# A change to a kernel

A Trainium2 kernel in Tile for eight cores. Each change is traced through the code before it is run; then its result is given, and at the end why.

## The inputs

From the reference program:

~~~python
kernel_name = 'mk_xattn_seq_d1_seqx_r2_ee4a18'
~~~

The reference program's inputs, by name, type and shape, before any split over the cores:

~~~text
x: bfloat16 [32, 512, 512]
ctx_1024: bfloat16 [32, 77, 512]
L0_xattn_norm_w: bfloat16 [512]
L0_xattn_Wq: bfloat16 [512, 512]
L0_xattn_Wkv: bfloat16 [1024, 512]
L0_xattn_Wo: bfloat16 [512, 512]
~~~

## The kernel

This version passes the check below.

~~~python
import numpy as np
import concourse.bass as bass
import concourse.tile as tile
from concourse import mybir
from concourse.libnrt import (
    PhysicalAddress,
    get_dma_mask_from_physical,
    logical_to_physical_core_id,
)
BF = mybir.dt.bfloat16
F32 = mybir.dt.float32
ALU = mybir.AluOpType
ACT = mybir.ActivationFunctionType
ET = mybir.EngineType
NB = 4
T = 512
D = 512
S = 77
H = 16
HD = 32
G = 4
SCALE = 1.0 / float(np.sqrt(HD))
EPS = 1e-6
def input_shard_spec():
    return {}
def _tables():
    half = HD // 2
    inv = 1.0 / 10000.0 ** (np.arange(half, dtype=np.float64) / half)
    freq = np.concatenate([inv, inv])
    fr = np.tile(freq, 4)
    c = np.arange(T)
    t = 4 * (c % 128) + c // 128
    ang = fr[:, None] * t[None, :]
    kk = np.arange(S)
    angk = fr[:, None] * kk[None, :]
    R = np.zeros((HD, HD))
    for d in range(half):
        R[d, d + half] = -1.0
        R[d + half, d] = 1.0
    Rb = np.kron(np.eye(4), R)
    cols = [
        np.eye(128),
        Rb.T,
        Rb,
        np.ones((128, 32)),
        np.cos(angk),
        np.sin(angk),
        np.cos(ang),
        np.sin(ang),
    ]
    return np.concatenate(cols, axis=1).astype(np.float32)
def kernel(tc: tile.TileContext, ins: dict, outs: list) -> None:
    nc = tc.nc
    x, ctx = ins["x"], ins["ctx_1024"]
    nw, wq, wkv, wo = (ins["L0_xattn_" + n] for n in ("norm_w", "Wq", "Wkv", "Wo"))
    out = outs[0]
    import ml_dtypes
    tab_np = _tables().astype(ml_dtypes.bfloat16)
    tab_d = nc.inline_tensor(tab_np, name="rope_tables")
    NT = tab_np.shape[1]
    pid = nc.sync.partition_id()
    from contextlib import ExitStack
    with ExitStack() as st:
        const = st.enter_context(tc.sbuf_pool(name="const", bufs=1))
        work = st.enter_context(tc.sbuf_pool(name="work", bufs=2))
        ps_s = st.enter_context(tc.psum_pool(name="ps_s", bufs=1))
        ps = st.enter_context(tc.psum_pool(name="ps", bufs=1))
        recv = const.tile([128, 7, NB, 4 * D], BF, name="recv")
        NK = 416 + 2 * S
        tab = const.tile([128, NK], BF, name="tab")
        tabq = const.tile([128, 2 * T], BF, name="tabq")
        ident = tab[:, 0:128]
        RbT = tab[:, 128:256]
        ones = tab[:, 384:416]
        cosk = tab[:, 416 : 416 + S]
        sink = tab[:, 416 + S : 416 + 2 * S]
        cosq = tabq[:, 0:T]
        sinq = tabq[:, T : 2 * T]
        x_sb = const.tile([128, NB, 4, D], BF, name="x_sb")
        ctx_sb = work.tile([S, NB, D], BF, name="ctx_sb", bufs=1)
        nw_sb = const.tile([128, 4], BF, name="nw_sb")
        nwf = const.tile([128, 4], F32, name="nwf")
        ss = const.tile([128, NB, 4], F32, name="ss")
        rr = const.tile([128, NB, 4], F32, name="rr")
        warm = const.tile([128, T], BF, name="warm")
        mhalf = const.tile([128, 4], F32, name="mhalf")
        ctxT = [const.tile([128, 4, S], BF, name=f"ctxT{i}") for i in range(NB)]
        K1 = [const.tile([128, G, S], BF, name=f"K1_{i}") for i in range(NB)]
        K2 = [const.tile([128, G, S], BF, name=f"K2_{i}") for i in range(NB)]
        V = [const.tile([S, D], BF, name=f"V{b}") for b in range(NB)]
        wT = {n: const.tile([128, 4, D], BF, name="w" + n) for n in "kqvo"}
        raw = {}
        wsrc = {"k": wkv[0:D, :], "q": wq, "v": wkv[D : 2 * D, :], "o": wo}
        def load_w(eng, nm):
            raw[nm] = work.tile([128, 4, D], BF, name="raw", bufs=2)
            eng.dma_start(out=raw[nm][:], in_=wsrc[nm].rearrange("(n p) d -> p n d", p=128))
        def load_x(b, th=None):
            js = slice(0, 4) if th is None else slice(2 * th, 2 * th + 2)
            nc.sync.dma_start(
                out=x_sb[:, b, js, :],
                in_=x[bass.ds(pid * NB + b, 1)].rearrange("o (p j) d -> p (o j) d", j=4)[:, js, :],
            )
        nc.scalar.dma_start(out=tab[:], in_=tab_d[:, 0:NK])
        load_w(nc.scalar, "k")
        with nc.allow_non_contiguous_dma(reason="512 norm weights"):
            nc.scalar.dma_start(out=nw_sb[:], in_=nw.rearrange("(k p) -> p k", p=128))
        nc.sync.dma_start(
            out=ctx_sb[:],
            in_=ctx[bass.ds(pid * NB, NB)].rearrange("b s d -> s b d"),
        )
        load_x(0, 0)
        load_w(nc.sync, "q")
        nc.sync.dma_start(out=tabq[:], in_=tab_d[:, NK : NK + 2 * T])
        load_x(0, 1)
        va, ac = nc.vector, nc.scalar
        rot = ["m0", "m1", "m2", "m3"]
        cnt = [0]
        lim = [4]
        def bank(shape, dt):
            t = ps.tile(shape, dt, name=rot[cnt[0] % lim[0]])
            cnt[0] += 1
            return t
        def copy(eng, o_, i_):
            if eng is nc.scalar:
                eng.copy(out=o_, in_=i_)
            else:
                eng.tensor_copy(out=o_, in_=i_)
        def w_trans(nm, k, eng):
            pt = bank([128, D], BF)
            for n in range(4):
                nc.tensor.transpose(pt[:, n * 128 : (n + 1) * 128], raw[nm][:, n, k * 128 : (k + 1) * 128], ident)
            if nm == "q":
                if eng is nc.scalar:
                    nc.scalar.activation(out=wT[nm][:, k, :], in_=pt[:], func=ACT.Copy, scale=nwf[:, k : k + 1])
                else:
                    nc.vector.tensor_scalar(out=wT[nm][:, k, :], in0=pt[:], scalar1=nwf[:, k : k + 1], scalar2=None, op0=ALU.mult)
            else:
                copy(eng, wT[nm][:, k, :], pt[:])
        def ctx_trans(b, eng):
            pt = bank([128, 4, 128], BF)
            for k in range(4):
                nc.tensor.transpose(pt[:, k, 0:S], ctx_sb[:, b, k * 128 : (k + 1) * 128], ident[0:S, 0:S])
            copy(eng, ctxT[b][:], pt[:, :, 0:S])
        KB, RB = {}, {}
        def key_mm(b, eng):
            pk = bank([128, G, S], F32)
            for g in range(G):
                for k in range(4):
                    nc.tensor.matmul(pk[:, g, :], lhsT=wT["k"][:, k, g * 128 : (g + 1) * 128], rhs=ctxT[b][:, k, :], start=k == 0, stop=k == 3)
            KB[b] = work.tile([128, G, S], BF, name="kb")
            copy(eng, KB[b][:], pk[:])
        def key_rot(b, eng):
            pr = bank([128, G, S], F32)
            nc.tensor.matmul(pr[:], lhsT=RbT, rhs=KB[b][:], start=True, stop=True)
            RB[b] = work.tile([128, G, S], BF, name="rb")
            copy(eng, RB[b][:], pr[:])
        def key_rope(b, e):
            kb, rb = KB[b], RB[b]
            ta = work.tile([128, G, S], BF, name="kta")
            tb = work.tile([128, G, S], BF, name="ktb")
            cb, sb = (t.unsqueeze(1).to_broadcast([128, G, S]) for t in (cosk, sink))
            mul, add, sub = ALU.mult, ALU.add, ALU.subtract
            e.tensor_tensor(out=K1[b][:], in0=kb[:], in1=cb, op=mul)
            e.tensor_tensor(out=K2[b][:], in0=kb[:], in1=sb, op=mul)
            e.tensor_tensor(out=ta[:], in0=rb[:], in1=sb, op=mul)
            e.tensor_tensor(out=tb[:], in0=rb[:], in1=cb, op=mul)
            e.tensor_tensor(out=K1[b][:], in0=K1[b][:], in1=ta[:], op=add)
            e.tensor_tensor(out=K2[b][:], in0=K2[b][:], in1=tb[:], op=sub)
        def values(b, eng):
            pv = bank([S, D], F32)
            for k in range(4):
                nc.tensor.matmul(pv[:], lhsT=ctxT[b][:, k, :], rhs=wT["v"][:, k, :], start=k == 0, stop=k == 3)
            copy(eng, V[b][:], pv[:])
        def square(b, j, eng):
            if eng is nc.scalar:
                junk = work.tile([128, D], BF, name="junkA", bufs=1)
                eng.activation(out=junk[:], in_=x_sb[:, b, j, :], func=ACT.Square, accum_out=ss[:, b, j : j + 1])
            elif eng is nc.gpsimd:
                junk = work.tile([128, D], F32, name="junkP", bufs=1)
                eng.tensor_tensor(out=junk[:], in0=x_sb[:, b, j, :], in1=x_sb[:, b, j, :], op=ALU.mult)
                eng.tensor_reduce(out=ss[:, b, j : j + 1], in_=junk[:], axis=mybir.AxisListType.X, op=ALU.add)
            else:
                junk = work.tile([128, D], BF, name="junkV", bufs=1)
                eng.scalar_tensor_tensor(out=junk[:], in0=x_sb[:, b, j, :], scalar=1.0, in1=x_sb[:, b, j, :], op0=ALU.mult, op1=ALU.mult, accum_out=ss[:, b, j : j + 1])
        def rstat(b, th):
            js = slice(2 * th, 2 * th + 2)
            nc.gpsimd.tensor_scalar(out=rr[:, b, js], in0=ss[:, b, js], scalar1=1.0 / D, scalar2=EPS, op0=ALU.mult, op1=ALU.add)
            nc.gpsimd.tensor_tensor(out=rr[:, b, js], in0=rr[:, b, js], in1=mhalf[:, 0:2], op=ALU.pow)
        xT, oT, y, AB, PP, RD = {}, {}, {}, {}, {}, {}
        HT = T // 2
        XN = {}
        def x_norm(hb, jj):
            b, th = divmod(hb, 2)
            j = 2 * th + jj
            XN[hb, jj] = work.tile([128, D], BF, name="xn")
            nc.vector.tensor_scalar(out=XN[hb, jj][:], in0=x_sb[:, b, j, :], scalar1=rr[:, b, j : j + 1], scalar2=None, op0=ALU.mult)
        def x_trans(hb, jj, eng):
            b, th = divmod(hb, 2)
            j = 2 * th + jj
            if jj == 0:
                xT[hb] = work.tile([128, 4, HT], BF, name="xT")
            xn = XN.pop((hb, jj))
            pt = bank([128, 4, 128], BF)
            for k in range(4):
                nc.tensor.transpose(pt[:, k, :], xn[:, k * 128 : (k + 1) * 128], ident)
            copy(eng, xT[hb][:, :, jj * 128 : (jj + 1) * 128], pt[:])
        def q_proj(u):
            hb, gp = divmod(u, 2)
            th = hb % 2
            pq = bank([128, 2, HT], F32)
            for gg in range(2):
                g = 2 * gp + gg
                for k in range(4):
                    nc.tensor.matmul(pq[:, gg, :], lhsT=wT["q"][:, k, g * 128 : (g + 1) * 128], rhs=xT[hb][:, k, :], start=k == 0, stop=k == 3)
            A = work.tile([128, 2, HT], BF, name="A")
            B = work.tile([128, 2, HT], BF, name="B")
            for t_, tb in ((A, cosq), (B, sinq)):
                w = tb[:, th * HT : (th + 1) * HT].unsqueeze(1).to_broadcast([128, 2, HT])
                nc.vector.tensor_tensor(out=t_[:], in0=pq[:], in1=w, op=ALU.mult)
            AB[u] = (A, B)
        def scores(u):
            hb, gp = divmod(u, 2)
            b = hb // 2
            sc = ps_s.tile([S, 4, 2, HT], F32, name="sc")
            for gg in range(2):
                for Kx, Q, first in ((K1, AB[u][0], True), (K2, AB[u][1], False)):
                    for h in range(4):
                        r = slice(32 * h, 32 * h + 32)
                        nc.tensor.matmul(sc[:, h, gg, :], lhsT=Kx[b][r, 2 * gp + gg, :], rhs=Q[r, gg, :], start=first, stop=not first)
            P = work.tile([S, 4, 2, HT], BF, name="P")
            nc.scalar.activation(out=P[:], in_=sc[:], func=ACT.Exp, scale=SCALE)
            PP[u] = P
        def dennum(u):
            hb, gp = divmod(u, 2)
            b = hb // 2
            P = PP.pop(u)
            den = ps.tile([128, 2, HT], F32, name="m2")
            num = ps.tile([128, 2, HT], F32, name="m3")
            for h in range(4):
                r = slice(32 * h, 32 * h + 32)
                nc.tensor.matmul(den[r], lhsT=ones[0:S, :], rhs=P[:, h], start=True, stop=True, tile_position=(0, 32 * h))
            for gg in range(2):
                for h in range(4):
                    r = slice(32 * h, 32 * h + 32)
                    c0 = (2 * gp + gg) * 128 + 32 * h
                    nc.tensor.matmul(num[r, gg, :], lhsT=V[b][:, c0 : c0 + 32], rhs=P[:, h, gg, :], start=True, stop=True, tile_position=(0, 32 * h))
            nc.scalar.activation(out=den[:], in_=den[:], func=ACT.Ln)
            rden = work.tile([128, 2, HT], BF, name="rden")
            nc.scalar.activation(out=rden[:], in_=den[:], func=ACT.Exp, scale=-1.0)
            RD[u] = (num, rden)
        def o_mult(u):
            hb, gp = divmod(u, 2)
            if gp == 0:
                oT[hb] = work.tile([128, G, HT], BF, name="oT")
            num, rden = RD.pop(u)
            nc.vector.tensor_tensor(out=oT[hb][:, 2 * gp : 2 * gp + 2, :], in0=num[:], in1=rden[:], op=ALU.mult)
        PO = {}
        def w_mm(hb, jj, gs, new=True):
            if gs[0] == 0 and new:
                PO[hb, jj] = bank([128, D], F32)[:]
            for g in gs:
                nc.tensor.matmul(PO[hb, jj], lhsT=oT[hb][:, g, jj * 128 : (jj + 1) * 128], rhs=wT["o"][:, g, :], start=g == 0, stop=g == 3)
        def w_add(hb, jj):
            b, th = divmod(hb, 2)
            if jj == 0:
                y[hb] = work.tile([128, 2, D], BF, name="y")
            nc.vector.tensor_tensor(out=y[hb][:, jj, :], in0=PO.pop((hb, jj)), in1=x_sb[:, b, 2 * th + jj, :], op=ALU.add)
        def ship(cc, hb, jj, nj, slot):
            b, th = divmod(hb, 2)
            j0 = 2 * th + jj
            f = slice(j0 * D, (j0 + nj) * D)
            sems = cc.sems[2 * slot : 2 * slot + 2]
            def dst_rows(bb):
                return out[bb].rearrange("(p j) d -> p j d", j=4)[:, j0 : j0 + nj, :]
            for arm in tc.SwitchCoreId([ET.Pool, ET.SP], n=128):
                rank = arm.logical % 8
                base = arm.logical - rank
                if rank:
                    dst = logical_to_physical_core_id(base, arm.node_id_4)
                    pa = PhysicalAddress.from_phys(dst, node_id=arm.node_id_4)
                    cc.remote_dma(
                        recv[:, rank - 1, b, f],
                        y[hb][:, jj : jj + nj].rearrange("p j d -> p (j d)"),
                        remote_sem=sems[rank // 4],
                        pid=pa.pnc,
                        routing_id=pa.rid,
                        dma_engine_mask=get_dma_mask_from_physical(int(arm), dst),
                    )
                else:
                    if hb == 0:
                        cc.wait_entry_barrier(synchronizes=[recv[:]])
                    nc.sync.dma_start(out=dst_rows(b), in_=y[hb][:, jj : jj + nj])
                    for half in range(2):
                        rs = range(max(4 * half, 1), 4 * half + 4)
                        inc = 0
                        for r in rs:
                            src = logical_to_physical_core_id(base + r, arm.node_id_4)
                            inc += bin(get_dma_mask_from_physical(src, int(arm))).count("1")
                        cc.wait_inc(sems[half], inc, acquire=[recv[:, rs[0] - 1 : rs[-1], b, f]])
                        for r in rs:
                            nc.sync.dma_start(
                                out=dst_rows(r * NB + b),
                                in_=recv[:, r - 1, b, f].rearrange("p (j d) -> p j d", j=nj),
                            )
        def heat(n):
            for _ in range(n):
                nc.tensor.matmul(hot[:], lhsT=warm[:, 0:128], rhs=warm[:], start=True, stop=True)
        sqe = nc.scalar
        NH = 2 * NB
        NU = 2 * NH
        with tc.collective(replica_groups=[list(range(8))], shared_outs=[recv[:]], sems=2 * (NH + 1)) as cc, \
                tc.manual_schedule(engines={ET.PE, ET.Activation, ET.DVE, ET.Pool}):
            nc.vector.memset(warm[:], 0.0)
            nc.gpsimd.memset(mhalf[:], -0.5)
            nc.scalar.preload_act_table_set("natural_log_exp_and_others")
            hot = ps_s.tile([128, T], F32, name="sc")
            heat(9)
            for k in range(4):
                w_trans("k", k, (va, ac)[k % 2])
            ctx_trans(0, ac)
            load_w(nc.sync, "v")
            heat(2)
            key_mm(0, ac)
            square(0, 0, va)
            square(0, 1, ac)
            rstat(0, 0)
            key_rot(0, ac)
            nc.vector.tensor_copy(out=nwf[:], in_=nw_sb[:])
            heat(2)
            for k in range(4):
                w_trans("q", k, (va, ac)[k % 2])
            x_norm(0, 0)
            x_norm(0, 1)
            x_trans(0, 0, ac)
            x_trans(0, 1, va)
            load_x(1)
            load_w(nc.sync, "o")
            for b in range(2, NB):
                load_x(b)
            heat(1)
            key_rope(0, va)
            q_proj(0)
            square(0, 2, ac)
            square(0, 3, ac)
            rstat(0, 1)
            x_norm(1, 0)
            x_norm(1, 1)
            x_trans(1, 0, va)
            heat(3)
            lim[0] = 2
            for s in range(NU + 2):
                if 2 <= s < NU + 2:
                    o_mult(s - 2)
                if s < NU:
                    scores(s)
                if s == 0:
                    for k in range(4):
                        w_trans("v", k, va)
                if s + 1 < NU:
                    q_proj(s + 1)
                if s == 0:
                    values(0, va)
                if 1 <= s <= NU:
                    dennum(s - 1)
                if s + 3 < NU:
                    x_trans(*divmod(s + 3, 2), va)
                if s == 2:
                    for k in range(4):
                        w_trans("o", k, (va, ac)[k % 2])
                w = s - 3
                if 0 <= w < NU - 2:
                    hb, jj = divmod(w, 2)
                    w_mm(hb, jj, range(G))
                    w_add(hb, jj)
                    if jj:
                        ship(cc, hb, 0, 2, hb)
                if s % 4 == 1 and s < 12:
                    b = s // 4 + 1
                    ctx_trans(b, va)
                    key_mm(b, va)
                if s % 4 == 2 and s < 12:
                    b = s // 4 + 1
                    key_rot(b, va)
                if s % 4 == 3 and s < 12:
                    values(s // 4 + 1, va)
                for i in range(4, 16):
                    if s == max(i - 6, 0):
                        square(*divmod(i, 4), sqe)
                        if i % 2:
                            rstat(i // 4, i % 4 // 2)
                if s % 4 == 2 and s < 12:
                    key_rope(s // 4 + 1, nc.gpsimd)
                if s + 4 < NU:
                    x_norm(*divmod(s + 4, 2))
                if s == NU:
                    fin = ps_s.tile([128, 2, D], F32, name="sc")
                    for jj in range(2):
                        PO[NH - 1, jj] = fin[:, jj, :]
                        w_mm(NH - 1, jj, range(2), False)
                if s == NU + 1:
                    for jj in range(2):
                        w_mm(NH - 1, jj, range(2, G))
                        w_add(NH - 1, jj)
                        ship(cc, NH - 1, jj, 1, NH - 1 + jj)
~~~

## The check

Each version is built for the chip and then run in the instruction-level simulator with its race detector on. The run must end, and the outputs must be finite and agree with the reference within bounds. A version can fail by a data race, a semaphore race, a deadlock, NaN or inf, wrong values, a read of memory that it has not written, or a refusal by the build. The simulator fills memory that was never written with NaN and refuses most reads of bytes that still belong to an earlier tile. Tile gives a tile its slot at its first write; tiles of one tag take their slots in the order in which the code first writes them, while other ready work may be reordered; a deadlock over slots is found when the kernel is built.

## Change 1, to the kernel above

~~~diff
--- before.py
+++ after.py
@@ -115,9 +115,11 @@
         va, ac = nc.vector, nc.scalar
         rot = ["m0", "m1", "m2", "m3"]
         cnt = [0]
-        lim = [4]
+        fixed = [None]
         def bank(shape, dt):
-            t = ps.tile(shape, dt, name=rot[cnt[0] % lim[0]])
+            if fixed[0] is not None:
+                return ps.tile(shape, dt, name=fixed[0])
+            t = ps.tile(shape, dt, name=rot[cnt[0] % 4])
             cnt[0] += 1
             return t
         def copy(eng, o_, i_):
@@ -216,8 +218,13 @@
             B = work.tile([128, 2, HT], BF, name="B")
             for t_, tb in ((A, cosq), (B, sinq)):
                 w = tb[:, th * HT : (th + 1) * HT].unsqueeze(1).to_broadcast([128, 2, HT])
+                pend.append((t_, pq, w))
+            AB[u] = (A, B)
+        pend = []
+        def q_rope():
+            for t_, pq, w in pend:
                 nc.vector.tensor_tensor(out=t_[:], in0=pq[:], in1=w, op=ALU.mult)
-            AB[u] = (A, B)
+            pend.clear()
         def scores(u):
             hb, gp = divmod(u, 2)
             b = hb // 2
@@ -340,58 +347,74 @@
             heat(1)
             key_rope(0, va)
             q_proj(0)
+            q_rope()
             square(0, 2, ac)
             square(0, 3, ac)
             rstat(0, 1)
             x_norm(1, 0)
             x_norm(1, 1)
             x_trans(1, 0, va)
-            heat(3)
-            lim[0] = 2
-            for s in range(NU + 2):
-                if 2 <= s < NU + 2:
+            scores(0)
+            x_trans(1, 1, va)
+            x_norm(2, 0)
+            q_proj(1)
+            for i in (4, 5):
+                square(1, i - 4, ac)
+            rstat(1, 0)
+            q_rope()
+            for k in range(4):
+                w_trans("v", k, va)
+            values(0, va)
+            fixed[0] = "m1"
+            q_proj(2)
+            for s in range(1, NU + 2):
+                b = s // 4 + 1
+                if s >= 2:
                     o_mult(s - 2)
                 if s < NU:
                     scores(s)
-                if s == 0:
-                    for k in range(4):
-                        w_trans("v", k, va)
-                if s + 1 < NU:
-                    q_proj(s + 1)
-                if s == 0:
-                    values(0, va)
-                if 1 <= s <= NU:
-                    dennum(s - 1)
                 if s + 3 < NU:
+                    fixed[0] = "m0"
                     x_trans(*divmod(s + 3, 2), va)
+                dennum(s - 1) if s <= NU else None
+                q_rope()
                 if s == 2:
                     for k in range(4):
+                        fixed[0] = ("m0", "m1")[k % 2]
                         w_trans("o", k, (va, ac)[k % 2])
+                i = s + 5
+                if i < 16:
+                    square(*divmod(i, 4), (ac, va)[i % 2])
+                if s + 4 < NU:
+                    x_norm(*divmod(s + 4, 2))
                 w = s - 3
                 if 0 <= w < NU - 2:
+                    fixed[0] = "m0"
                     hb, jj = divmod(w, 2)
                     w_mm(hb, jj, range(G))
+                fixed[0] = "m1"
+                if b < NB:
+                    if s == 1:
+                        ctx_trans(1, va)
+                        key_mm(1, va)
+                    elif s % 4 == 0:
+                        ctx_trans(b, va)
+                    elif s % 4 == 1:
+                        key_mm(b, va)
+                    elif s % 4 == 2:
+                        key_rot(b, va)
+                    else:
+                        values(b, va)
+                if s + 2 < NU:
+                    q_proj(s + 2)
+                if 0 <= w < NU - 2:
                     w_add(hb, jj)
                     if jj:
                         ship(cc, hb, 0, 2, hb)
-                if s % 4 == 1 and s < 12:
-                    b = s // 4 + 1
-                    ctx_trans(b, va)
-                    key_mm(b, va)
-                if s % 4 == 2 and s < 12:
-                    b = s // 4 + 1
-                    key_rot(b, va)
-                if s % 4 == 3 and s < 12:
-                    values(s // 4 + 1, va)
-                for i in range(4, 16):
-                    if s == max(i - 6, 0):
-                        square(*divmod(i, 4), sqe)
-                        if i % 2:
-                            rstat(i // 4, i % 4 // 2)
-                if s % 4 == 2 and s < 12:
-                    key_rope(s // 4 + 1, nc.gpsimd)
-                if s + 4 < NU:
-                    x_norm(*divmod(s + 4, 2))
+                if i < 16 and i % 2:
+                    rstat(i // 4, i % 4 // 2)
+                if b < NB and s % 4 == 2:
+                    key_rope(b, nc.gpsimd)
                 if s == NU:
                     fin = ps_s.tile([128, 2, D], F32, name="sc")
                     for jj in range(2):
~~~

### Trace

1. The diff, hunk by hunk.
   - `bank`: `lim` is dropped and `fixed` names one tag when set. It touches PSUM tags m0 to m3.
   - `q_proj`/`q_rope`: the two `tensor_tensor` reads of `pq` move into `q_rope`, through `pend`.
   - Prologue: `heat(3)` goes. `scores(0)`, `x_trans(1, 1)`, `x_norm(2, 0)`, `q_proj(1)`, squares 4 and 5, `rstat(1, 0)`, the v weights, `values(0)` and `q_proj(2)` come before the loop.
   - Loop: it starts at s = 1, with m0/m1 fixed by use. `square` takes i = s + 5, alternating ACT and DVE. `x_norm` moves up. `rstat` and `key_rope` go to the end.

2. Does a pending `pq` block its own bank? `q_proj(2)` takes m1 before the loop. At s = 1 the next allocations are `x_trans(2, 0)` on m0 and `dennum(0)` on m2/m3. Then `q_rope()` reads m1, and only after it do `ctx_trans(1)`, `key_mm(1)` and `q_proj(3)` take m1. At s = 2, `q_rope` comes before the four `w_trans("o")`, which use m0 and m1. At s = 13 the last `q_proj(15)` is written; its rope is at s = 14 and `scores(15)` at s = 15. Every m1 reader is emitted before the next m1 writer, so no slot cycle forms.

3. Is m0 overwritten while `PO` is waiting? `w_mm` writes m0, then `fixed[0] = "m1"` covers everything up to `w_add`. The next m0 tile is `x_trans` in the following iteration, after `w_add`. m2 and m3 are read by `o_mult(s - 2)` at the top of iteration s, before `dennum(s - 1)` writes them. The PSUM total is unchanged: `sc` takes four banks of 2 KiB and m0 to m3 take four.

4. Do the two-slot work tags hold? A and B of unit u are first written by the `q_rope` of iteration u − 1, after `scores(u - 1)`; the older user of that slot, unit u − 2, was read by `scores(u - 2)`. `xT[2]` is first written at s = 1, when `q_proj(0)` and `q_proj(1)` are already emitted. `xT[3]` comes at s = 3, after `q_proj(3)` at s = 1. `P[s]` comes before `dennum(s - 1)`, so only two are alive. These tags close.

5. Are the keys and values ready? For b = 1: `ctx_trans` and `key_mm` at s = 1, `key_rot` and `key_rope` at s = 2, `values` at s = 3, and `scores(4)` at s = 4. For b = 2: s = 4, 5, 6 and 7, before `scores(8)`. For b = 3: s = 8 to 11, before `scores(12)`. At s = 12, b is 4 and the block is skipped. Batch 0 has its keys and values from the prologue.

6. Is each new operand legal? `square` on `va` uses the existing `scalar_tensor_tensor` branch, with SBUF operands. The rope still takes one PSUM input, which satisfies the limit of one PSUM tensor input that the Trainium skill states in "PSUM — Partial Sum Buffer". Nothing new is put on Pool with a PSUM operand.

7. Who writes the statistics that the moved `x_norm` reads? `x_norm(hb, jj)` takes `scalar1=rr[:, b, j : j + 1]` with `b, th = divmod(hb, 2)` and j = 2·th + jj. For `x_norm(2, 0)` this gives b = 1, th = 0, j = 0, so the read is `rr[:, 1, 0:1]`.
   The printed prologue order is:
   - `x_norm(2, 0)`
   - `q_proj(1)`
   - `for i in (4, 5): square(1, i - 4, ac)`
   - `rstat(1, 0)`
   
   The only writers of `rr` are the two instructions in `rstat`. Before this point the calls are `rstat(0, 0)` and `rstat(0, 1)`, which write `rr[:, 0, 0:2]` and `rr[:, 0, 2:4]`. So `rr[:, 1, 0:1]` has no writer when it is read.

8. Could the scheduler put `rstat(1, 0)` first? Dependencies come from the traced order: the read is traced first, so the later write is ordered behind it as a write after a read. DVE and Pool are also listed in `tc.manual_schedule`. No memset covers `rr`, and it sits in `const` with `bufs=1`, so no earlier tile left values there. In the unchanged version, squares 4 to 6 and `rstat(1, 0)` at s = 0 preceded `x_norm(4)` in the same iteration, which is the order this diff reverses.

9. Does the same thing recur in the loop? At s = 2, i = 7: `square(1, 3, va)`, then `x_norm(3, 0)`, which reads `rr[:, 1, 2:3]`. `rstat(1, 1)` is called at the foot of s = 2, after that read. At s = 4, i = 9: `x_norm(4, 0)` reads `rr[:, 2, 0:1]` and `rstat(2, 0)` comes at the foot. At s = 10, i = 15: `x_norm(7, 0)` reads `rr[:, 3, 2:3]` before `rstat(3, 1)`. Odd trips are safe: at s = 1, `x_norm(2, 1)` reads `rr[:, 1, 1:2]`, written by the prologue's `rstat(1, 0)`. So even trips 2 to 10 repeat the fault.

10. Where would the value go? The unwritten scalar multiplies the whole of `XN[2, 0]`, which `x_trans(2, 0)` transposes into `xT[2]`. `q_proj(4)` then carries it to the scores and the output. Memory never written holds NaN in the simulator, so if the read itself did not stop the run, NaN would follow from it.

11. Weighing: slots, banks, keys and values close. The read of `rr[:, 1, 0:1]` in the prologue is certain on every schedule and is met before the loop starts; the even-trip reads come later. The cause is a read of bytes with no writer, and NaN is its consequence. The forecast is a failure by a read of memory never written, with a NaN report as the nearest alternative.

Verdict before the run: it reads memory that it has not written, or goes out of bounds (chance of passing: 3 in 100).

### Result

The version read memory that it had not written, or went out of bounds.

~~~text
concourse.bass_interp.WorkerFailure: Worker process crashed during simulation: 1 (exit code 1), 2 (exit code 1), 3 (exit code 1), 4 (exit code 1), 5 (exit code 1), 6 (exit code 1), 7 (exit code 1), 8 (exit code 1)
Worker 1 raised RuntimeError: Attempt to read data for sbuf tensor rr_116 (id: 14) accessed memory that's uninitialized
(The other workers' errors are in this exception's `raised`, and on stderr.)
~~~

## Trying a fix

Steps 7 and 9 found this fault. The message's uninitialized sbuf tensor `rr_116` is likely the tile `rr`: `x_norm(2, 0)` reads it before `rstat(1, 0)`, and even trips 2 to 10 repeat the slip with the `rstat` at their foot. Both places need the statistic first.

~~~diff
--- before.py
+++ after.py
@@ -357,9 +357,9 @@
             scores(0)
             x_trans(1, 1, va)
-            x_norm(2, 0)
             q_proj(1)
             for i in (4, 5):
                 square(1, i - 4, ac)
             rstat(1, 0)
+            x_norm(2, 0)
             q_rope()
             for k in range(4):
@@ -386,4 +386,6 @@
                 if i < 16:
                     square(*divmod(i, 4), (ac, va)[i % 2])
+                    if i % 2:
+                        rstat(i // 4, i % 4 // 2)
                 if s + 4 < NU:
                     x_norm(*divmod(s + 4, 2))
@@ -412,6 +414,4 @@
                     if jj:
                         ship(cc, hb, 0, 2, hb)
-                if i < 16 and i % 2:
-                    rstat(i // 4, i % 4 // 2)
                 if b < NB and s % 4 == 2:
                     key_rope(b, nc.gpsimd)
~~~

Each `rstat` now precedes every `x_norm` that reads its columns: squares 4 and 5 feed the prologue's call, and squares i - 1 and i feed each call in the loop. DVE now waits for Pool within a trip, but Pool's earlier work depends only on instructions already issued, so no cycle forms. The order of the `xn` tiles and all space totals are unchanged. The remaining risk is a slot or schedule fault that the early stop hid. Chance of passing: 90 in 100.

The patched version passed the check.

The run confirms that the order square, `rstat`, `x_norm` closes the fault in this check; it was not run on a chip. The patch cures the fault and keeps the new staging, but DVE now waits on Pool inside the prologue and each even trip from 2 to 10. Calling those squares and `rstat` a trip earlier, as the first kernel did, would be another place to mend. No hunk was tested alone.

## Why change 1 failed

The rule that decides the case comes from the check and from Tile's use of the traced order: bytes that the core itself writes must have a writer traced before the first reader that needs their values, since a write traced later is queued behind the read.

The first kernel was protected at s = 0 by calling `rstat(1, 0)` above `x_norm(2, 0)` within the trip, and after that by calling each `rstat` at least a trip before its first reader (`s == max(i - 6, 0)`).

On a chip the values would likely be wrong: the code would scale x by whatever `rr` held (not run).

The trace in hindsight. The forecast before the first run was right. Step 7 decided it, and step 8 closed the escape by reordering. Two details of step 3 do not hold. The last `x_trans` is at s = 12, so from s = 12 to 15 the next m0 tile is the `w_mm` of the following trip, and after the `w_mm` of s = 16 there is none; each such tile comes after `w_add`. And `o_mult` reads only m3 (`num`) and the SBUF tile `rden`; m2 (`den`) is read by the `Ln` and `Exp` activations inside `dennum` itself, before the next `dennum` writes it. The finding of step 3 stands. The first result settles step 10's doubt: the read itself stopped the run, before any NaN reached an output. The later faults of step 9, even trips 2 to 10, recount correctly but were not reached by that run. The patched version has none of them, since each `rstat` now stands right after its second square and above the trip's `x_norm`. Its pass bears out the findings of steps 2 to 5 on slots, banks, keys and values in the simulator. No step rested on left-out lines.

To carry over. When a software pipeline is re-staged and a consumer moves above its statistics, list for each first read the producer call with the same indices already traced, in the prologue and on both odd and even trips.
